# A change to a kernel

A Trainium2 kernel in raw Bass. Each change is traced through the code before it is run; then its result is given, and at the end why.

## The inputs

The reference program's inputs, by name, type and shape:

~~~text
x: float32 [128, 64, 128]
ctx_1024: float32 [128, 64, 128]
mask_Bx1xS2_ik1: int32 [128, 1, 64]
L0_attn_norm_w: float32 [128]
L0_attn_w_in: float32 [4624, 128]
L0_attn_conv_w: float32 [256, 4]
L0_attn_conv_b: float32 [256]
L0_attn_A_log: float32 [16]
L0_attn_dt_bias: float32 [16]
L0_attn_D_skip: float32 [256]
L0_attn_w_out: float32 [128, 256]
L0_attn_w_write: float32 [128, 128]
L0_attn_w_read: float32 [128, 128]
L0_attn_decay: float32 []
L0_xattn_Wq: float32 [128, 128]
L0_xattn_bq: float32 [128]
L0_xattn_Wk: float32 [128, 128]
L0_xattn_bk: float32 [128]
L0_xattn_Wv: float32 [128, 128]
L0_xattn_bv: float32 [128]
L0_xattn_Wo: float32 [128, 128]
L0_xattn_bo: float32 [128]
L0_xattn_g0: float32 [128]
L0_xattn_beta0: float32 [128]
L0_ffn_w1: float32 [512, 128]
L0_ffn_conv_w: float32 [512, 1, 3]
L0_ffn_conv_b: float32 [512]
L0_ffn_w2: float32 [128, 512]
~~~

## The kernel

This version passes the check below. Parts that the changes do not touch are left out, as marked.

~~~python
import concourse.bass as bass
from concourse import mybir
from contextlib import ExitStack
import numpy as np
F32 = mybir.dt.float32
BF16 = mybir.dt.bfloat16
F32R = mybir.dt.float32r
I32 = mybir.dt.int32
ALU = mybir.AluOpType
ACT = mybir.ActivationFunctionType
AX = mybir.AxisListType
D = 128
L = 64
SEQS = 128
GS = 8
T = 4
GT = GS * L
NG = SEQS // GS
H = 16
E = 16
HH = H // 2
JJ = 2
K_CONV = 4
FF = 512
FB = FF // 128
# ... lines 26 to 30 left out
MASKED = -1.0e30
LOOP_FROM, LOOP_TO = 4, 14
V_MOVES = H
MAGIC = 12582912.0
# ... lines 35 to 38 left out
        self.sem, self.per = sem, per_group
    def at(self, group, events):
        value = group * self.per + events
        return max(value, 0) if isinstance(value, int) else value
class Chain:
    def __init__(self, sem, per_group):
        self.sem, self.per, self.k = sem, per_group, 0
    def link(self, eng, group, ins):
        self.k = self.k % self.per + 1
        ins.then_inc(self.sem, 1)
        eng.wait_ge(self.sem, group * self.per + self.k)
A_XT, A_DT, A_VAL, A_GATE, A_VT, A_USES = 1, 2, (3, 4), (5, 6), 7, 8
C_K, C_VW, C_OUT, C_ST, C_VV, C_ACC, C_X1, C_Q, C_SC, C_EW, C_O = range(1, 12)
C_USES = C_O
D_XQ, D_H, D_U, D_QT, D_Y, D_USES = 1, 2, (6, 7, 10, 12), (8, 9, 13, 14), (11, 15), 15
def active(group):
    return not isinstance(group, int) or 0 <= group < NG
def build(nc, x, ctx_t, mask, norm_w, wb, wc, w_val, w_gate, w_dt, conv_w, conv_b, d_skip, a_log, dt_bias,
          w_out, w_write, w_read, decay, wq, bq, wk, bk, wv_t, bv, wo, bo, g0, beta0,
          w1_t, f_conv_w, f_conv_b, w2_t, ident,
          mask_lhs, mask_rhs, dec_lhs, dec_rhs, dec_sel, scan_keep, mem_exp, mem_mask, out):
    ctx = ExitStack()
    with ctx:
        def sb(name, shape, dt=F32):
            return ctx.enter_context(nc.sbuf_tensor(name, shape, dt))
        def pb(name):
            return ctx.enter_context(nc.psum_tensor(name, [128, 512], F32))
# ... lines 66 to 72 stand in the diff
        wvg_lo = sb("wvg_lo", [128, 2 * JJ, 128], F32R)
        wdt = sb("wdt", [128, DT_ROWS])
        cw = sb("cw", [128, JJ, K_CONV])
        cb = sb("cb", [128, JJ])
        dsk = sb("dsk", [128, JJ])
        neg_a = sb("neg_a", [DT_ROWS, 1])
        dtb = sb("dtb", [DT_ROWS, 1])
        keep = sb("keep", [DT_ROWS, GT])
        wout = sb("wout", [128, JJ, 128])
# ... lines 82 to 91 left out
        w1 = sb("w1", [128, FF], F32R)
# ... lines 93 to 117 left out
        v_bd = [sb(f"v_bd{i}", [128, GS, HH, 2 * E]) for i in range(2)]
        gT = [sb(f"gT{i}", [128, JJ, GT]) for i in range(2)]
        P = sb("P", [128, 2, H, HALF * L])
        decL = sb("decL", [128, GS, 128], BF16)
        decR = sb("decR", [128, HH, GS, L], BF16)
        selL = sb("selL", [128, 128], BF16)
        negR = sb("negR", [128, HH * L], BF16)
        sel = sb("sel", [DT_ROWS, HH + 2])
        Lm = sb("Lm", [128, 2, 512])
        ML = sb("ML", [128, 2, 512])
        yd = sb("yd", [128, JJ, HALF * L])
# ... lines 129 to 137 stand in the diff
        kT = sb("kT", [128, GT])
        vw = sb("vw", [128, T, 128])
        r1 = sb("r1", [128, T, 128])
        st_c = sb("st_c", [128, T, 6])
        mv_c = sb("mv_c", [128, T, 2])
        ve_c = sb("ve_c", [128, T])
        rs_c = sb("rs_c", [128, T])
        x1 = sb("x1", [128, T, 128])
        x1T = vv[:, :, :].rearrange("p t d -> p (t d)")
        qT = sb("qT", [128, GT])
        sc = sb("sc", [128, T, L])
        mx = sb("mx", [128, T])
# ... lines 150 to 152 left out
        o = sb("o", [128, T, 128])
        x2 = [sb(f"x2_{i}", [128, T, 128]) for i in range(2)]
        am = sb("am", [128, T])
        qs = sb("qs", [128, T])
        xq_hi = sb("xq_hi", [128, GT], F32R)
        xq_lo = sb("xq_lo", [128, GT], F32R)
        fa = sb("fa", [128, 2, GS, L])
        u = sb("u", [128, FB, GT])
        um = sb("um", [128, T])
# ... lines 162 to 168 stand in the diff
        mv_d = sb("mv_d", [128, T, 2])
        ve_d = sb("ve_d", [128, T])
        rs_d = sb("rs_d", [128, T])
        x3 = sb("x3", [128, T, 128])
        pP = [pb("pP0"), pb("pP1")]
        pA, pDec, pM, pY, pC, pD = (pb(n) for n in ("pA", "pDec", "pM", "pY", "pC", "pD"))
        s_head = sem("head_weights_loaded")
        s_w = sem("weights_loaded")
        s_later = sem("later_weights_loaded")
# ... lines 178 to 181 left out
        def sig(name, per):
            return Signal(sem(name), per)
# ... lines 184 to 202 left out
        dec_ready = sig("dec_ready", 2)
        p_mm = sig("p_mm", H)
        p_copied = sig("p_copied", H)
        dec_mm = sig("dec_mm", UNITS)
        L_ready = sig("L_ready", UNITS)
        m_mm = sig("m_mm", UNITS)
        ML_ready = sig("ML_ready", UNITS)
        y_mm = sig("y_mm", UNITS)
        yd_ready = sig("yd_ready", 2)
# ... lines 212 to 226 stand in the diff
        o2_ready = sig("o2_ready", 1)
        xq_ready = sig("xq_ready", 1)
        xq_hi_ready = sig("xq_hi_ready", 1)
        d_mm = sig("d_mm", D_USES)
        d_read = sig("d_read", D_USES)
        f_base = sig("f_base", FB)
        f_tanh = sig("f_tanh", FB)
        u_most_ready = sig("u_most_ready", FB - 1)
# ... lines 235 to 248 stand in the diff
        ch_u = Chain(sem("ch_u"), FB - 1)
        ch_o = Chain(sem("ch_o"), 1)
        ch_exp = Chain(sem("ch_exp"), 1)
        wb_s = P[:, 0, 0:8, :].rearrange("p a b -> p (a b)").rearrange("p (h d) -> p h d", d=128)
        wc_s = P[:, 1, 0:8, :].rearrange("p a b -> p (a b)").rearrange("p (h d) -> p h d", d=128)
        w_write_s, w_read_s, wvt_s, wo_s = (u[:, 0, 128 * k:128 * k + 128] for k in range(4))
        bv_s, decay_s, a_log_s = u[:, 1, 0:1], u[:, 1, 1:2], u[0:DT_ROWS, 1, 2:3]
        wvg = fa[:, 1, :, :].rearrange("p a b -> p (a b)").rearrange("p (k d) -> p k d", d=128)
# ... lines 257 to 264 left out
        loads = [
            (id_f[:, :], ident), (nw[:, :], norm_w), (wvg[:, 0:JJ, :], w_val), (wvg[:, JJ:2 * JJ, :], w_gate),
            (wdt[:, :], w_dt), (dtb[:, :], dt_bias), (a_log_s, a_log), (cw[:, :, :], conv_w),
            (cb[:, :], conv_b), (keep[:, :], scan_keep), (mask_lhs_s, mask_lhs), (mask_rhs_s, mask_rhs),
            (dec_lhs_s, dec_lhs), (dec_rhs_s, dec_rhs), (sel[:, :], dec_sel), (dsk[:, :], d_skip),
        ]
        later_loads = [
            (decay_s, rows(decay)), (w_write_s, w_write), (w_read_s, w_read), (wvt_s, wv_t), (wo_s, wo),
            (bv_s, bv), (w1_f, w1_t), (w2_f, w2_t), (mem_exp_s, mem_exp), (mem_mask_s, mem_mask),
# ... lines 274 to 279 stand in the diff
        POOL_SETUP, ACT_FIRST, ACT_SETUP, PE_SETUP = 10, 5, 9, 5
        DVE_FIRST, DVE_MIDDLE, DVE_SETUP = 7, 12, 29
        block = ctx.enter_context(nc.Block())
        def iterations(eng, body, weights_ready=None):
            for g in range(-1, LOOP_FROM):
                body(g, g % 2)
                if g == -1 and weights_ready:
                    weights_ready()
# ... lines 288 to 294 left out
        def flat(ap):
            return ap.rearrange("p a b -> p (a b)")
        def seqs(ap):
            return ap.rearrange("p (s l) -> p s l", l=L)
        def tiles(ap):
            return ap.rearrange("p (t d) -> p t d", d=128)
        def each_tile(row):
            return row.unsqueeze(1).broadcast_to([128, T, 128])
        @block.sync
        def _(sp):
            def load_x(n):
                if active(n):
                    sp.wait_ge(xs_ready.sem, xs_ready.at(n - 1, 1))
# ... lines 308 to 317 stand in the diff
                    sp.dma_start(ctxT[:, :], ctx_t[c]).then_inc(ctx_loaded.sem, 16)
            def move_v(n, par):
                if active(n):
                    for jj in range(JJ):
                        sp.wait_ge(vT_ready.sem, vT_ready.at(n, jj + 1))
                        for q in range(4):
                            for h2 in range(2):
                                hh = 4 * jj + q
                                sp.dma_start(v_nat[E * hh:E * hh + E, :, h2, :],
                                             seqs(vT[par][32 * q + E * h2:32 * q + E * h2 + E, jj, :]))\
                                  .then_inc(v_nat_ready.sem, 16)
            def store(d):
                if active(d):
                    sp.wait_ge(x3_ready.sem, x3_ready.at(d, 1))
                    sp.dma_start(out[d], x3[:, :, :]).then_inc(stored.sem, 16)
            sp.dma_start(wb_s, wb).then_inc(s_head, 16)
            load_x(0)
            for dst, src in loads[ON_ACT:]:
                sp.dma_start(dst, src).then_inc(s_w, 16)
            load_x(1)
            for dst, src in later_loads[ON_ACT:]:
                sp.dma_start(dst, src).then_inc(s_later, 16)
# ... lines 340 to 345 left out
            iterations(sp, body)
            sp.wait_ge(stored.sem, stored.at(NG - 1, 16))
        @block.gpsimd
        def _(pool):
# ... lines 350 to 360 left out
            def softplus_sum(n):
                pool.wait_ge(ln_ready.sem, ln_ready.at(n, 1))
                pool.tensor_tensor(z_dt[:, :], z_dt[:, :], sp_dt[:, :], ALU.add).then_inc(sp_ready.sem, 1)
            def cum_rest(n):
                pool.wait_ge(cum_hi_ready.sem, cum_hi_ready.at(n, 1))
                pool.tensor_tensor(cum[:, :], cum[:, :], cum3_f, ALU.subtract).then_inc(cum_rest_ready.sem, 1)
            def gate_y(g, par, half):
                if active(g):
# ... lines 369 to 372 left out
                    pool.tensor_tensor(Yg[:, :, lo:lo + HALF * L], yd[:, :, :],
                                       gT[par][:, :, lo:lo + HALF * L], ALU.mult)\
                        .then_inc(Yg_ready.sem, 1)
            def silu(chain, group, v, pre):
                chain.link(pool, group, pool.tensor_tensor(v, v, pre, ALU.mult))
                return pool.tensor_tensor(v, v, pre, ALU.add)
            def value_silu(n, par, jj):
                pool.wait_ge(val_tanh.sem, val_tanh.at(n, jj + 1))
                silu(ch_v, n, vT[par][:, jj, :], flat(conv[:, :, :])).then_inc(vT_ready.sem, 1)
            def ffn_silu(d, c):
                pool.wait_ge(f_tanh.sem, f_tanh.at(d, c + 1))
                silu(ch_u, d, u[:, c, :], flat(fa[:, c % 2, :, :])).then_inc(u_most_ready.sem, 1)
# ... lines 385 to 387 left out
            def x1_shifted(c):
                pool.wait_ge(x1_ready.sem, x1_ready.at(c, 1))
                pool.tensor_tensor(r1[:, :, :], x1[:, :, :], each_tile(beta_b[:, :]), ALU.add)\
                    .then_inc(x1b_ready.sem, 1)
            def attention_added(c):
                pool.wait_ge(on_ready.sem, on_ready.at(c, 1))
                ch_o.link(pool, c, pool.tensor_tensor(o[:, :, :], o[:, :, :], each_tile(g0_b[:, :]), ALU.mult))
                pool.wait_ge(x1b_ready.sem, x1b_ready.at(c, 1))
                pool.tensor_tensor(o[:, :, :], o[:, :, :], r1[:, :, :], ALU.add).then_inc(o2_ready.sem, 1)
# ... lines 397 to 408 left out
            pool.tensor_copy(decL[MASK_ROWS, :, :], mask_lhs_s.unsqueeze(1).broadcast_to([32, GS, 128]))\
# ... lines 410 to 442 left out
        def _(act):
# ... lines 444 to 448 left out
            for b in range(4):
                act.wait_ge(s_pe0, b + 1)
                act.activation(flat(G_hi[:, 4 * b:4 * b + 4, :]), pP[b % 2][:, :], ACT.Copy)\
# ... lines 452 to 455 left out
            def copy_p(n, half, pair):
                if not active(n):
                    return
                k = HH * half + pair
# ... lines 460 to 462 left out
                act.activation(flat(P[:, half, 2 * pair:2 * pair + 2, :]), pP[k % 2][:, :], ACT.Copy)\
# ... lines 464 to 468 left out
            def conv_bias(n, jj):
                act.wait_ge(a_mm.sem, a_mm.at(n, A_VAL[jj]))
                act.wait_ge(vT_ready.sem, vT_ready.at(n, jj))
                act.activation(conv[:, :, :], seqs(pA[:, :]), ACT.Identity,
                               bias=cb[:, jj:jj + 1], scale=cw[:, jj, K_CONV - 1:K_CONV])\
                   .then_inc(conv_base.sem, 1)
            def value_tanh(n, par, jj):
# ... lines 476 to 478 left out
                act.activation(vT[par][:, jj, :], flat(conv[:, :, :]), ACT.Tanh, scale=0.5)\
                   .then_inc(val_tanh.sem, 1)
            def norm_weight(n, par):
                act.wait_ge(a_mm.sem, a_mm.at(n, A_XT))
                act.wait_ge(m_mm.sem, m_mm.at(n - 2, UNITS))
                act.activation(xn_hi[par][:, :], pA[:, :], ACT.Copy, scale=nw[:, 0:1])
                act.activation(flat(xnT[par][:, :, :]), pA[:, :], ACT.Copy, scale=nw[:, 0:1])\
                   .then_inc(a_read.sem, 1)
            def rms_apply(n):
# ... lines 488 to 491 left out
                for t in range(T):
                    last = act.activation(xs[:, t, :], x_in[:, t, :], ACT.Copy, scale=rstd_a[:, t:t + 1])
                last.then_inc(xs_ready.sem, 1)
            def softplus_parts(n):
                act.wait_ge(a_mm.sem, a_mm.at(n, A_DT))
                act.wait_ge(cum_ready.sem, cum_ready.at(n - 1, 1))
                act.activation(z_dt[:, :], pA[0:DT_ROWS, :], ACT.Relu, bias=dtb[:, 0:1])
                act.activation(na_dt[:, :], pA[0:DT_ROWS, :], ACT.Abs, bias=dtb[:, 0:1]).then_inc(a_read.sem, 1)
            def softplus_log(n):
                act.wait_ge(a_read.sem, a_read.at(n, A_DT))
                ch_exp.link(act, n, act.activation(na_dt[:, :], na_dt[:, :], ACT.Exp, scale=-1.0))
                act.activation(sp_dt[:, :], na_dt[:, :], ACT.Ln, bias=1.0).then_inc(ln_ready.sem, 1)
# ... lines 504 to 507 left out
            def place_v(n, par, half):
                act.wait_ge(a_mm.sem, a_mm.at(n, A_VT + half))
                act.wait_ge(y_mm.sem, y_mm.at(n - 2, UNITS))
                for h2 in range(2):
                    rows_h2 = slice(64 * h2, 64 * h2 + 64)
                    last = act.activation(
                        v_bd[par][rows_h2, HALF * half:HALF * half + HALF, :, E * h2:E * h2 + E],
                        pA[rows_h2, :].rearrange("p (s h e) -> p s h e", s=HALF, h=HH), ACT.Copy)
                last.then_inc(a_read.sem, 1)
            def cum_high(n):
                act.wait_ge(run_ready.sem, run_ready.at(n, 1))
                act.wait_ge(dec_ready.sem, dec_ready.at(n - 1, 2))
                act.activation(cum[:, :], run_dt[:, :], ACT.Copy, scale=neg_a[:, 0:1])
                act.activation(cum3_f, run_dt[:, :], ACT.Copy, scale=neg_a[:, 0:1]).then_inc(cum_hi_ready.sem, 1)
            def cum_middle(n):
                act.wait_ge(cum_rest_ready.sem, cum_rest_ready.at(n, 1))
                act.activation(cum3_f[32:64], cum[32:64, :], ACT.Copy)
                act.activation(cum3_f[64:DT_ROWS], cum[64:DT_ROWS, :], ACT.Copy).then_inc(cum_mid_ready.sem, 1)
            def copy_xq_hi(d):
                act.wait_ge(d_mm.sem, d_mm.at(d, D_XQ))
                act.activation(xq_hi[:, :], pD[:, :], ACT.Copy).then_inc(xq_hi_ready.sem, 1)
            def ffn_bias(d, c):
                act.wait_ge(d_mm.sem, d_mm.at(d, D_H + c))
                if c >= 2:
                    act.wait_ge(u_most_ready.sem, u_most_ready.at(d, c - 1))
                act.activation(fa[:, c % 2, :, :], seqs(pD[:, :]), ACT.Identity,
                               bias=fcb[:, c:c + 1], scale=fcw[:, c, 1:2]).then_inc(f_base.sem, 1)
            def ffn_tanh(d, c):
                act.wait_ge(d_read.sem, d_read.at(d, D_H + c))
                act.activation(u[:, c, :], flat(fa[:, c % 2, :, :]), ACT.Tanh, scale=0.5)\
# ... lines 538 to 545 stand in the diff
                act.activation(qa[:, t % 2, :], qa[:, t % 2, :], ACT.Copy, scale=us[:, t:t + 1], bias=MAGIC)\
                   .then_inc(rounded.sem, 1)
            def copy_qT(d, t):
# ... lines 549 to 561 stand in the diff
                    last = act.activation(ew[mine, :, mine], sc[mine, :, :], ACT.Exp)
                last.then_inc(ew_ready.sem, 1)
            rms_apply(0)
            act.wait_ge(s_dve0, DVE_FIRST)
            def memory_mask():
                act.activation(decR[MASK_ROWS, :, :, :].rearrange("p h s l -> p (h s) l"),
                               mask_rhs_s.unsqueeze(1).broadcast_to([32, HH * GS, L]), ACT.Copy)\
                   .then_inc(s_act0, 1)
                act.wait_ge(s_later, LATER_LOADED)
                act.activation(e_decay, decay_s, ACT.Exp, scale=-1.0).then_inc(s_act0, 1)
                act.wait_ge(s_act0, ACT_FIRST + 2)
                act.activation(ln1p, e_decay, ACT.Ln, bias=1.0).then_inc(s_act0, 1)
# ... lines 574 to 577 left out
            def body(g, par):
                n, c, d, e = g + 1, g - 1, g - 2, g - 3
                A, B, C, Df, De = (active(k) for k in (n, g, c, d, e))
                for s in range(UNITS):
# ... lines 582 to 588 left out
                    if Df and s == 5:
# ... lines 590 to 593 left out
                    if Df:
# ... lines 595 to 602 left out
                    if C:
                        if s == 0:
                            copy_c(c, C_K, kT[:, :], pC[:, :], ACT.Identity, bias=bk_s[:, 0:1])
                        if s == 1:
                            copy_c(c, C_OUT, outT[:, 0:GT], pC[:, :])
                        if s == 2:
                            copy_c(c, C_VV, flat(vv[:, :, :]), pC[:, :])
                        if s == 4:
                            copy_c(c, C_X1, x1T, pC[:, :])
                        if s == 6:
                            copy_c(c, C_EW, flat(ewT[:, :, :]), pC[:, :])
                    if Df:
# ... lines 615 to 625 left out
                    if Df and s in (2, 3):
                        ffn_tanh(d, 2 * s - 4)
                    copy_p(pn, half, pair + 1)
                    if Df and s in (6, 7):
                        quant_hidden(d, s - 4)
                    if Df:
# ... lines 632 to 644 left out
                    if C:
                        if s == 0:
                            copy_c(c, C_VW, flat(vw[:, :, :]), pC[:, :])
                        if s == 4:
                            copy_c(c, C_Q, qT[:, :], pC[:, :], ACT.Identity, bias=bq_s[:, 0:1],
# ... lines 650 to 652 left out
                    if Df and s in (2, 3):
# ... lines 654 to 664 left out
        def _(dve):
            def stats(chain, group, src, st, mv):
                for t in range(T):
                    last = dve.bn_stats(st[:, t, :], src[:, t, :])
                chain.link(dve, group, last)
# ... lines 670 to 672 left out
                chain.link(dve, group, last)
            def rms_stats(n):
# ... lines 675 to 678 left out
                ch_z.link(dve, n, dve.tensor_tensor(ms_a[:, :], mv_a[:, :, 0], mv_a[:, :, 0], ALU.mult))
                dve.scalar_tensor_tensor(ms_a[:, :], ms_a[:, :], RMS_EPS, mv_a[:, :, 1], ALU.add, ALU.add)\
# ... lines 681 to 684 left out
            def step0(ins):
                done[0] += 1
                ins.then_inc(s_dve0, 1)
                dve.wait_ge(s_dve0, done[0])
            step0(dve.tensor_copy(flat(wvg_hi[:, :, :]), flat(wvg[:, :, :])))
            step0(dve.tensor_tensor(flat(wvg_lo[:, :, :]), flat(wvg[:, :, :]),
                                    flat(wvg_hi[:, :, :]).bitcast(F32), ALU.subtract))
            for b in range(4):
                dve.wait_ge(s_act0, b + 1)
                four = slice(4 * b, 4 * b + 4)
                step0(dve.tensor_tensor(flat(G_lo[:, four, :]), pP[b % 2][:, :],
                                        flat(G_hi[:, four, :]).bitcast(F32), ALU.subtract))
            dve.wait_ge(s_act0, ACT_FIRST)
            step0(dve.tensor_scalar(neg_a[:, :], neg_a[:, :], -1.0, None, ALU.mult))
            assert done[0] == DVE_FIRST
            dve.wait_ge(s_pool0, POOL_SETUP)
            def weight_sums():
                dve.wait_ge(s_later, LATER_LOADED)
                dve.wait_ge(s_act0, ACT_FIRST + 3)
                step0(dve.tensor_scalar(log_gamma, ln1p, -1.0, None, ALU.mult))
                step0(dve.memset(ones, 1.0))
                step0(dve.tensor_scalar(bv_cols, ones, bv_s, None, ALU.mult))
                step0(dve.tensor_reduce(ws[:, 0:1], w1_f, AX.X, ALU.add, apply_absolute_value=True))
# ... lines 708 to 715 stand in the diff
                dve.wait_ge(s_pe0, PE_SETUP)
                step0(dve.tensor_scalar(wmem[:, :], pC[:, 0:128], 0.5, None, ALU.mult))
                step0(dve.tensor_copy(wvo[:, :], pC[:, 128:256]))
                step0(dve.tensor_tensor(bo_b[:, :], pC[:, 256:384], bo_b[:, :], ALU.add))
                step0(dve.tensor_scalar(w_mean, pC[:, 384:386], 1.0 / (FF * D), 1e-5, ALU.mult, ALU.max))
                step0(dve.reciprocal(w_scale, w_mean))
                for k, w, dst in ((0, w1_f, w1[:, :]), (1, w2_f, w2[:, :, :].rearrange("p c n -> p (c n)"))):
                    step0(dve.tensor_scalar(w, w, ws[:, 2 + k:3 + k], MAGIC, ALU.mult, ALU.add))
                    step0(dve.tensor_scalar(w, w, MAGIC, 1.0, ALU.subtract, ALU.min))
                    step0(dve.tensor_scalar(dst, w, -1.0, None, ALU.max))
                step0(dve.tensor_scalar(flat(fcw[:, :, :]), flat(fcw[:, :, :]), ws[:, 0:1], None, ALU.mult))
                step0(dve.tensor_scalar(w2_dequant, ws[:, 1:2], 0.5, None, ALU.mult))
                assert done[0] == DVE_SETUP, done[0]
            def normalise(dst, src, mv, rs):
                for t in range(T):
                    last = dve.tensor_scalar(dst[:, t, :], src[:, t, :], mv[:, t, 0:1], rs[:, t:t + 1],
                                             ALU.subtract, ALU.mult)
                return last
            def split_xn(n, par):
                xn = flat(xnT[par][:, :, :])
                dve.wait_ge(a_read.sem, a_read.at(n, A_XT))
                dve.tensor_tensor(xn_lo[par][:, :], xn, xn_hi[par][:, :].bitcast(F32), ALU.subtract)\
                   .then_inc(xn_split.sem, 1)
            def conv_taps(n, jj):
                dve.wait_ge(conv_base.sem, conv_base.at(n, jj + 1))
                for back in range(1, K_CONV):
                    late = conv[:, :, back:]
                    ins = dve.scalar_tensor_tensor(
                        late, seqs(pA[:, :])[:, :, 0:L - back],
                        cw[:, jj, K_CONV - 1 - back:K_CONV - back], late, ALU.mult, ALU.add)
                    if back < K_CONV - 1:
                        ch_a.link(dve, n, ins)
                ins.then_inc(a_read.sem, 1)
            def running_sum(n):
                dve.wait_ge(sp_ready.sem, sp_ready.at(n, 1))
                dve.wait_ge(cum_hi_ready.sem, cum_hi_ready.at(n - 1, 1))
                dve.tensor_tensor_scan(run_dt[:, :], keep[:, :], z_dt[:, :], 0.0, ALU.mult, ALU.add)\
                   .then_inc(run_ready.sem, 1)
            def gate_silu(n, par, jj):
                dve.wait_ge(gate_tanh.sem, gate_tanh.at(n, jj + 1))
                dve.scalar_tensor_tensor(gT[par][:, jj, :], gT[par][:, jj, :], 1.0, pA[:, :], ALU.add, ALU.mult)\
                   .then_inc(a_read.sem, 1)
            def cum_low(n):
                low = slice(64, DT_ROWS)
                dve.wait_ge(cum_mid_ready.sem, cum_mid_ready.at(n, 1))
                dve.tensor_tensor(cum3_f[low], cum[low, :], cum3_f[low], ALU.subtract)\
                   .then_inc(cum_ready.sem, 1)
            def place_decay(n, half):
# ... lines 764 to 768 left out
                for hh in range(HH):
                    dve.tensor_scalar(decR[0:DT_ROWS, hh, mine, :], cum3[:, mine, :], sel[:, hh:hh + 1], None, ALU.mult)
                for h2 in range(2):
                    last = dve.tensor_scalar(decL[0:DT_ROWS, mine, L * h2:L * h2 + L], cum3[:, mine, :],
                                             sel[:, HH + h2:HH + h2 + 1], None, ALU.mult)
                last.then_inc(dec_ready.sem, 1)
            def decayed(g, s):
# ... lines 776 to 778 left out
                dve.tensor_tensor(ML[:, s % 2, :], pM[:, :], Lm[:, s % 2, :], ALU.mult)\
                   .then_inc(ML_ready.sem, 1)
            def add_skip(g, par, half):
                if not active(g):
                    return
                dve.wait_ge(y_mm.sem, y_mm.at(g, HALF * (half + 1)))
                dve.wait_ge(Yg_ready.sem, Yg_ready.at(g, half))
                w = HALF * L
                for jj in range(JJ):
                    last = dve.scalar_tensor_tensor(yd[:, jj, :], vT[par][:, jj, w * half:w * half + w],
                                                    dsk[:, jj:jj + 1], pY[:, w * jj:w * jj + w],
# ... lines 790 to 799 stand in the diff
                   .then_inc(c_read.sem, 1)
            def first_norm(c):
                dve.wait_ge(c_mm.sem, c_mm.at(c, C_ACC))
                dve.wait_ge(res_loaded.sem, res_loaded.at(c, 16))
                dve.wait_ge(o2_ready.sem, o2_ready.at(c - 1, 1))
                dve.scalar_tensor_tensor(flat(r1[:, :, :]), flat(x_res[:, :, :]), 2.0, pC[:, :],
                                         ALU.mult, ALU.add).then_inc(c_read.sem, 1)
                dve.wait_ge(c_read.sem, c_read.at(c, C_ACC))
                stats(ch_c, c, r1, st_c, mv_c)
                dve.tensor_scalar(ve_c[:, :], mv_c[:, :, 1], LN_EPS, None, ALU.add).then_inc(ve_ready.sem, 1)
# ... lines 810 to 825 stand in the diff
                ch_c.link(dve, c, dve.reciprocal(sw[:, :], sw[:, :]))
            def second_norm(c):
                dve.wait_ge(c_mm.sem, c_mm.at(c, C_O))
                dve.wait_ge(d_mm.sem, d_mm.at(c - 1, D_XQ))
                for t in range(T):
                    last = dve.scalar_tensor_tensor(o[:, t, :], pC[:, 128 * t:128 * t + 128], sw[:, t:t + 1],
                                                    bo_b[:, :], ALU.mult, ALU.add)
                last.then_inc(c_read.sem, 1)
                dve.wait_ge(c_read.sem, c_read.at(c, C_O))
                stats(ch_c, c, o, st_c, mv_c)
                dve.tensor_scalar(ve_c[:, :], mv_c[:, :, 1], LN_EPS, None, ALU.add).then_inc(ve_ready.sem, 1)
# ... lines 837 to 839 left out
            def third_norm(c):
                dve.wait_ge(o2_ready.sem, o2_ready.at(c, 1))
                stats(ch_c, c, o, st_c, mv_c)
                dve.tensor_scalar(ve_c[:, :], mv_c[:, :, 1], LN_EPS, None, ALU.add).then_inc(ve_ready.sem, 1)
            def third_apply(c, par):
                dve.wait_ge(rs_ready.sem, rs_ready.at(c, 3))
                ch_c.link(dve, c, normalise(x2[par], o, mv_c, rs_c))
            def quantise(c, par):
                ch_c.link(dve, c, dve.tensor_reduce(am[:, :], x2[par][:, :, :], AX.X, ALU.max,
                                                    apply_absolute_value=True))
                ch_c.link(dve, c, dve.tensor_scalar(am[:, :], am[:, :], 1e-5, 1.0 / 127.0, ALU.max, ALU.mult))
                ch_c.link(dve, c, dve.reciprocal(qs[:, :], am[:, :]))
                for t in range(T):
                    last = dve.tensor_scalar(o[:, t, :], x2[par][:, t, :], qs[:, t:t + 1], MAGIC,
                                             ALU.mult, ALU.add)
                ch_c.link(dve, c, last)
                for t in range(T):
                    last = dve.tensor_scalar(o[:, t, :], o[:, t, :], MAGIC, am[:, t:t + 1],
                                             ALU.subtract, ALU.mult)
                last.then_inc(xq_ready.sem, 1)
            def xq_low(d):
                dve.wait_ge(xq_hi_ready.sem, xq_hi_ready.at(d, 1))
                dve.tensor_tensor(xq_lo[:, :], pD[:, :], xq_hi[:, :].bitcast(F32), ALU.subtract)\
                   .then_inc(d_read.sem, 1)
            def ffn_taps(d, c):
                dve.wait_ge(f_base.sem, f_base.at(d, c + 1))
                h, acc = seqs(pD[:, :]), fa[:, c % 2, :, :]
                ch_d.link(dve, d, dve.scalar_tensor_tensor(acc[:, :, 1:], h[:, :, 0:L - 1], fcw[:, c, 0:1],
                                                           acc[:, :, 1:], ALU.mult, ALU.add))
                dve.scalar_tensor_tensor(acc[:, :, 0:L - 1], h[:, :, 1:], fcw[:, c, 2:3],
                                         acc[:, :, 0:L - 1], ALU.mult, ALU.add).then_inc(d_read.sem, 1)
            def ffn_silu(d, c):
                dve.wait_ge(f_tanh.sem, f_tanh.at(d, c + 1))
                dve.scalar_tensor_tensor(u[:, c, :], u[:, c, :], 1.0, flat(fa[:, c % 2, :, :]),
                                         ALU.add, ALU.mult).then_inc(u_last_ready.sem, 1)
            def hidden_scale(d, t):
                dve.wait_ge(d_read.sem, d_read.at(d, D_U[t]))
                ch_d.link(dve, d, dve.tensor_reduce(um[:, t:t + 1], qa[:, t % 2, :], AX.X, ALU.max,
                                                    apply_absolute_value=True))
# ... lines 879 to 890 stand in the diff
                dve.wait_ge(d_mm.sem, d_mm.at(d, D_Y[pair]))
                for k in range(2):
                    t = 2 * pair + k
                    last = dve.scalar_tensor_tensor(r3[:, t, :], pD[:, 128 * k:128 * k + 128], um[:, t:t + 1],
                                                    x2[par][:, t, :], ALU.mult, ALU.add)
                last.then_inc(d_read.sem, 1)
            def last_norm(d):
                dve.wait_ge(d_read.sem, d_read.at(d, D_USES))
                stats(ch_l, d, r3, st_d, mv_d)
                dve.tensor_scalar(ve_d[:, :], mv_d[:, :, 1], LN_EPS, None, ALU.add).then_inc(ve3_ready.sem, 1)
# ... lines 901 to 904 left out
            def body(g, par):
                n, c, d, e = g + 1, g - 1, g - 2, g - 3
                A, B, C, Df, De = (active(k) for k in (n, g, c, d, e))
# ... lines 908 to 913 left out
                if Df:
# ... lines 915 to 921 left out
                if Df:
                    third_apply(d, par)
                multiply_decay(1)
                if Df:
# ... lines 926 to 928 left out
                if Df:
# ... lines 930 to 935 left out
                if Df:
# ... lines 937 to 939 left out
                if Df:
                    ffn_taps(d, 1)
                multiply_decay(3)
                if Df:
# ... lines 944 to 946 left out
                if Df:
                    ffn_taps(d, 3)
                if Df:
                    ffn_silu(d, 3)
                if C:
                    first_apply(c)
                if A:
                    running_sum(n)
                multiply_decay(4)
# ... lines 956 to 963 stand in the diff
                    hidden_scale(d, 1)
                if De:
                    last_norm(e)
# ... lines 967 to 976 stand in the diff
                multiply_decay(6)
                if C:
                    softmax_sum(c)
                if Df:
# ... lines 981 to 988 stand in the diff
                place_decay(n, 0)
                multiply_decay(7)
                if Df:
# ... lines 992 to 999 stand in the diff
        @block.tensor
        def _(pe):
            pe.wait_ge(s_head, 32)
            for b in range(4):
                if b >= 2:
                    pe.wait_ge(s_dve0, 3 + b - 2)
                for k in range(4):
                    h = 4 * b + k
# ... lines 1008 to 1012 left out
            def weight_products():
# ... lines 1014 to 1016 left out
                pe.matmul(pC[:, 0:128], w_write_s, w_read_s, start=True, stop=True)
                pe.matmul(pC[:, 128:256], wvt_s, wo_s, start=True, stop=True)
                pe.matmul(pC[:, 256:384], bv_cols, wo_s, start=True, stop=True)
                pe.matmul(pC[:, 384:386], ones, ws[:, 0:2], start=True, stop=True).then_inc(s_pe0, 1)
# ... lines 1021 to 1025 left out
            def c_turn(c, use):
                pe.wait_ge(c_read.sem, c_read.at(c, use - 1))
# ... lines 1028 to 1033 left out
            def head_pair(n, par, half, pair):
                if not active(n):
                    return
                k = HH * half + pair
# ... lines 1038 to 1053 left out
            def scores(g, par, s):
                if s % HALF == 0:
                    pe.wait_ge(p_copied.sem, p_copied.at(g, HH * (s // HALF + 1)))
                pe.wait_ge(ML_ready.sem, ML_ready.at(g, s))
                l0 = (s % HALF) * L
                for h2 in range(2):
                    last = pe.matmul(pM[64 * h2:64 * h2 + 64, :], xnT[par][:, s, :],
                                     P[:, s // HALF, HH * h2:HH * h2 + HH, l0:l0 + L], start=True, stop=True)
                last.then_inc(m_mm.sem, 1)
            def head_values(g, par, s):
# ... lines 1064 to 1069 left out
                for hh in range(HH):
# ... lines 1071 to 1075 left out
            def transpose4(bank, src, ident_t):
                for t in range(T):
                    last = pe.transpose(bank[:, 128 * t:128 * t + 128], src[:, t, :], ident_t)
                return last
            def x_transposed(n):
                pe.wait_ge(xs_ready.sem, xs_ready.at(n, 1))
                a_turn(n, A_XT)
                transpose4(pA, xs, id_f[:, :]).then_inc(a_mm.sem, 1)
# ... lines 1084 to 1089 left out
            def project_dt(n, par):
                a_turn(n, A_DT)
                pe.matmul(pA[0:DT_ROWS, :], wdt[:, :], flat(xnT[par][:, :, :]), start=True, stop=True)\
                  .then_inc(a_mm.sem, 1)
            def v_transposed(n, half):
                pe.wait_ge(v_nat_ready.sem, v_nat_ready.at(n, 16 * V_MOVES))
                a_turn(n, A_VT + half)
                for k in range(HALF):
                    s = HALF * half + k
                    last = pe.transpose(pA[:, 128 * k:128 * k + 128], flat(v_nat[:, s, :, :]), id_f[:, :])
                last.then_inc(a_mm.sem, 1)
            def output_projection(c):
                pe.wait_ge(Yg_ready.sem, Yg_ready.at(c, 2))
                c_turn(c, C_OUT)
                pe.matmul(pC[:, :], wout[:, 0, :], Yg[:, 0, :], start=True, stop=False)
                pe.matmul(pC[:, :], wout[:, 1, :], Yg[:, 1, :], start=False, stop=True).then_inc(c_mm.sem, 1)
            def out_tile(t, later=0):
                return outT[:, 128 * t + later:128 * t + 128 + later]
            def bank(b, t):
                return b[:, 128 * t:128 * t + 128]
            def memory_scores(c):
                c_turn(c, C_ST)
                for t in range(T):
                    last = pe.matmul(bank(pC, t), out_tile(t), out_tile(t), start=True, stop=True)
                last.then_inc(c_mm.sem, 1)
            def memory_values(c):
                c_turn(c, C_VV)
                for t in range(T):
                    last = pe.matmul(bank(pC, t), out_tile(t, 1), wmem[:, :], start=True, stop=True)
                last.then_inc(c_mm.sem, 1)
            def keys(c):
                pe.wait_ge(ctx_loaded.sem, ctx_loaded.at(c, 16))
                c_turn(c, C_K)
                pe.matmul(pC[:, :], wk_s[:, :], ctxT[:, :], start=True, stop=True).then_inc(c_mm.sem, 1)
            def memory_read(c):
                c_turn(c, C_ACC)
                for t in range(T):
                    pe.matmul(bank(pC, t), out_tile(t), id_f[:, :], start=True, stop=False)
                    last = pe.matmul(bank(pC, t), SM[:, t, :], vv[:, t, :], start=False, stop=True)
                last.then_inc(c_mm.sem, 1)
            def context_values(c):
                c_turn(c, C_VW)
                for t in range(T):
                    last = pe.matmul(bank(pC, t), ctxT[:, 128 * t:128 * t + 128], wvo[:, :],
                                     start=True, stop=True)
                last.then_inc(c_mm.sem, 1)
            def x1_transposed(c):
                pe.wait_ge(x1_ready.sem, x1_ready.at(c, 1))
                c_turn(c, C_X1)
                transpose4(pC, x1, id_f[:, :]).then_inc(c_mm.sem, 1)
            def queries(c):
                c_turn(c, C_Q)
# ... lines 1142 to 1151 stand in the diff
                c_turn(c, C_EW)
                transpose4(pC, ew, id_f[:, :]).then_inc(c_mm.sem, 1)
            def attend(c):
                c_turn(c, C_O)
                for t in range(T):
                    last = pe.matmul(bank(pC, t), ewT[:, t, :], vw[:, t, :], start=True, stop=True)
                last.then_inc(c_mm.sem, 1)
            def quantised_transposed(d):
                pe.wait_ge(xq_ready.sem, xq_ready.at(d, 1))
                d_turn(d, D_XQ)
                transpose4(pD, o, id_f[:, :]).then_inc(d_mm.sem, 1)
            def ffn_up(d, c):
                d_turn(d, D_H + c)
                w = w1[:, 128 * c:128 * c + 128]
                pe.matmul(pD[:, :], w, xq_hi[:, :], start=True, stop=False)
                pe.matmul(pD[:, :], w, xq_lo[:, :], start=False, stop=True).then_inc(d_mm.sem, 1)
            def hidden_transposed(d, t):
                pe.wait_ge(u_most_ready.sem, u_most_ready.at(d, FB - 1))
                pe.wait_ge(u_last_ready.sem, u_last_ready.at(d, 1))
                d_turn(d, D_U[t])
                for c in range(FB):
# ... lines 1173 to 1183 stand in the diff
                d_turn(d, D_Y[pair])
                for k in range(2):
                    for c in range(FB):
                        last = pe.matmul(bank(pD, k), qiT[:, k, c, :], w2[:, c, :],
                                         start=(c == 0), stop=(c == FB - 1))
                last.then_inc(d_mm.sem, 1)
            def body(g, par):
                n, c, d, e = g + 1, g - 1, g - 2, g - 3
                A, B, C, Df, De = (active(k) for k in (n, g, c, d, e))
                for s in range(UNITS):
# ... lines 1194 to 1204 left out
                    if Df:
# ... lines 1206 to 1242 left out
                    if Df:
# ... lines 1244 to 1269 left out
        for chain in (ch_z, ch_a, ch_c, ch_d, ch_l, ch_v, ch_u, ch_o, ch_exp):
            assert chain.k == chain.per
def layouts(inp):
# ... lines 1273 to 1287 left out
    later = np.zeros((L, HH, L), np.float32)
    for m in range(L):
        later[m, :, :m] = MASKED
    first, others = slice(0, L // 2), slice(L // 2, L)
    dec_lhs = np.zeros((128, 2 * L), np.float32)
    dec_rhs = np.zeros((128, HH, L), np.float32)
    dec_lhs[MASK_ROWS], dec_rhs[MASK_ROWS] = eye[first], later[others]
    dec_sel = np.zeros((DT_ROWS, HH + 2), np.float32)
    for k in range(PARTS):
        for h in range(H):
            row, h2, hh = 32 * k + h, h // HH, h % HH
            dec_lhs[row, L * h2:L * h2 + L] = 1.0
            dec_rhs[row, hh] = -1.0
            dec_sel[row, hh] = dec_sel[row, HH + h2] = 1.0
# ... lines 1302 to 1308 left out
    return {
        "x": a["x"].reshape(NG, T, 128, D).transpose(0, 2, 1, 3),
        "ctx_t": a["ctx_1024"].reshape(NG, GT, D).transpose(0, 2, 1),
        "mask": a["mask_Bx1xS2_ik1"].reshape(NG, T, 2, L).transpose(0, 2, 1, 3),
# ... lines 1313 to 1340 left out
        "w2_t": a[ffn + "w2"].T.reshape(FB, 128, D).transpose(1, 0, 2).reshape(128, FF),
# ... lines 1342 to 1344 left out
        "dec_lhs": dec_lhs,
        "dec_rhs": dec_rhs.reshape(128, HH * L),
# ... lines 1347 to 1365 left out
~~~

## The check

Each version is built for the chip and then run in the instruction-level simulator with its race detector on. The run must end, and the outputs must be finite and agree with the reference within bounds. A version can fail by a data race, a semaphore race, a deadlock, NaN or inf, wrong values, a read of memory that it has not written, or a refusal by the build. The simulator fills memory that was never written with NaN and refuses most reads of bytes that still belong to an earlier tile.

## Change 1, to the kernel above

~~~diff
--- before.py
+++ after.py
@@ -66,7 +66,6 @@
         def sem(name):
             return ctx.enter_context(nc.semaphore(name))
         id_f = sb("id_f", [128, 128])
-        id_b = sb("id_b", [128, 128], BF16)
         G_hi = sb("G_hi", [128, H, 128], F32R)
         G_lo = sb("G_lo", [128, H, 128], F32R)
         wvg_hi = sb("wvg_hi", [128, 2 * JJ, 128], F32R)
@@ -129,9 +128,10 @@
         Yg = sb("Yg", [128, JJ, GT])
         x_res = sb("x_res", [128, T, 128])
         ctxT = sb("ctxT", [128, GT])
-        m_in = sb("m_in", [128, T, L], I32)
-        m01 = sb("m01", [128, T, L], BF16)
-        mneg = sb("mneg", [128, T, L])
+        m_in = sb("m_in", [2, T, L], I32)
+        m_rows = sb("m_rows", [2, T * L], BF16)
+        halves_f = sb("halves_f", [2, 128])
+        halves = sb("halves", [2, 128], BF16)
         outT = sb("outT", [128, GT + 1])
         SM = sb("SM", [128, T, 128])
         vv = sb("vv", [128, T, 128])
@@ -162,7 +162,6 @@
         us = sb("us", [128, T])
         ud = sb("ud", [128, T])
         qa = fa[:, :, :, :].rearrange("p k s l -> p k (s l)")
-        qi = sb("qi", [128, 2, FF], BF16)
         qiT = sb("qiT", [128, 2, FB, 128], BF16)
         r3 = sb("r3", [128, T, 128])
         st_d = sb("st_d", [128, T, 6])
@@ -212,15 +211,14 @@
         Yg_ready = sig("Yg_ready", 2)
         res_loaded = sig("res_loaded", 16)
         ctx_loaded = sig("ctx_loaded", 16)
-        m_loaded = sig("m_loaded", 32)
-        m01_ready = sig("m01_ready", 1)
+        m_loaded = sig("m_loaded", 16)
+        m_ready = sig("m_ready", 1)
         c_mm = sig("c_mm", C_USES)
         c_read = sig("c_read", C_USES)
         ve_ready = sig("ve_ready", 3)
         rs_ready = sig("rs_ready", 3)
         x1_ready = sig("x1_ready", 1)
         x1b_ready = sig("x1b_ready", 1)
-        sc_ready = sig("sc_ready", 1)
         ew_ready = sig("ew_ready", 1)
         sum_ready = sig("sum_ready", 1)
         on_ready = sig("on_ready", 1)
@@ -235,14 +233,13 @@
         u_last_ready = sig("u_last_ready", 1)
         rounded = sig("rounded", T)
         us_ready = sig("us_ready", T)
-        qi_ready = sig("qi_ready", T)
         ve3_ready = sig("ve3_ready", 1)
         rs3_ready = sig("rs3_ready", 1)
         x3_ready = sig("x3_ready", 1)
         stored = sig("stored", 16)
         ch_z = Chain(sem("ch_z"), 3)
         ch_a = Chain(sem("ch_a"), 4)
-        ch_c = Chain(sem("ch_c"), 15)
+        ch_c = Chain(sem("ch_c"), 14)
         ch_d = Chain(sem("ch_d"), 14)
         ch_l = Chain(sem("ch_l"), 2)
         ch_v = Chain(sem("ch_v"), JJ)
@@ -274,6 +271,7 @@
             (wout[:, :, :], w_out), (wq_s[:, :], wq), (wk_s[:, :], wk), (bq_s[:, :], bq), (bk_s[:, :], bk),
             (bo_b[:, :], rows(bo)), (g0_b[:, :], rows(g0)), (beta_b[:, :], rows(beta0)),
             (fcw[:, :, :], f_conv_w), (fcb[:, :], f_conv_b),
+            (halves_f[0:1, :], dec_lhs[0:1, :]), (halves_f[1:2, :], dec_lhs[HH:HH + 1, :]),
         ]
         LOADED, LATER_LOADED = 16 * len(loads), 16 * len(later_loads)
         ON_ACT = 8
@@ -308,10 +306,8 @@
                     sp.dma_start(x_in[:, :, :], x[n]).then_inc(x_loaded.sem, 16)
             def load_c(c):
                 if active(c):
-                    sp.wait_ge(m01_ready.sem, m01_ready.at(c - 1, 1))
-                    for s in range(2):
-                        row = mask[c, s].unsqueeze(0).broadcast_to([64, T, L])
-                        sp.dma_start(m_in[64 * s:64 * s + 64, :, :], row).then_inc(m_loaded.sem, 16)
+                    sp.wait_ge(m_ready.sem, m_ready.at(c - 1, 1))
+                    sp.dma_start(m_in[:, :, :], mask[c]).then_inc(m_loaded.sem, 16)
                     sp.wait_ge(c_read.sem, c_read.at(c - 1, C_ACC))
                     sp.dma_start(x_res[:, :, :], x[c]).then_inc(res_loaded.sem, 16)
                     sp.wait_ge(c_mm.sem, c_mm.at(c - 1, C_VW))
@@ -538,8 +534,6 @@
                    .then_inc(f_tanh.sem, 1)
             def copy_uT(d, t):
                 act.wait_ge(d_mm.sem, d_mm.at(d, D_U[t]))
-                if t >= 2:
-                    act.wait_ge(qi_ready.sem, qi_ready.at(d, t - 1))
                 act.activation(qa[:, t % 2, :], pD[:, :], ACT.Copy).then_inc(d_read.sem, 1)
             def quant_hidden(d, t):
                 act.wait_ge(us_ready.sem, us_ready.at(d, t + 1))
@@ -549,13 +543,13 @@
                 act.wait_ge(d_mm.sem, d_mm.at(d, D_QT[t]))
                 if t >= 2:
                     act.wait_ge(d_mm.sem, d_mm.at(d, D_Y[0]))
-                act.activation(flat(qiT[:, t % 2, :, :]), pD[:, 0:256].bitcast(BF16), ACT.Copy)\
+                act.activation(flat(qiT[:, t % 2, :, :]), pD[:, :], ACT.Copy, bias=-MAGIC)\
                    .then_inc(d_read.sem, 1)
             def copy_c(c, use, dst, src, func=ACT.Copy, **kw):
                 act.wait_ge(c_mm.sem, c_mm.at(c, use))
                 act.activation(dst, src, func, **kw).then_inc(c_read.sem, 1)
             def attention_exp(c):
-                act.wait_ge(sc_ready.sem, sc_ready.at(c, 1))
+                act.wait_ge(c_read.sem, c_read.at(c, C_SC))
                 act.wait_ge(c_mm.sem, c_mm.at(c - 1, C_EW))
                 for s in range(2):
                     mine = slice(64 * s, 64 * s + 64)
@@ -708,8 +702,8 @@
                 step0(dve.tensor_reduce(ws[:, 1:2], w2_f, AX.X, ALU.add, apply_absolute_value=True))
                 assert done[0] == DVE_MIDDLE
             def weights():
+                step0(dve.tensor_copy(halves[:, :], halves_f[:, :]))
                 step0(dve.tensor_scalar(bq_s[:, :], bq_s[:, :], float(D) ** -0.5, None, ALU.mult))
-                step0(dve.tensor_copy(id_b[:, :], id_f[:, :]))
                 step0(dve.tensor_scalar(wout[:, :, :], wout[:, :, :], 0.25, None, ALU.mult))
                 dve.wait_ge(s_act0, ACT_SETUP)
                 step0(dve.tensor_tensor(mem[:, :], mem[:, :], mem_mask_s, ALU.mult))
@@ -790,10 +784,9 @@
                                                     ALU.mult, ALU.add)
                 last.then_inc(yd_ready.sem, 1)
             def mask_values(c):
-                dve.wait_ge(m_loaded.sem, m_loaded.at(c, 32))
-                dve.tensor_scalar(m01[:, :, :], m_in[:, :, :], 0.0, None, ALU.not_equal)
-                dve.tensor_scalar(mneg[:, :, :], m_in[:, :, :], 0.0, -1.0e9, ALU.is_equal, ALU.mult)\
-                   .then_inc(m01_ready.sem, 1)
+                dve.wait_ge(m_loaded.sem, m_loaded.at(c, 16))
+                dve.tensor_scalar(m_rows[:, :], flat(m_in[:, :, :]), 0.0, MASKED, ALU.is_equal, ALU.mult)\
+                   .then_inc(m_ready.sem, 1)
             def memory_decay(c):
                 dve.wait_ge(c_mm.sem, c_mm.at(c, C_ST))
                 dve.tensor_tensor(SM[:, :, :], tiles(pC[:, :]), each_tile(mem[:, :]), ALU.mult)\
@@ -810,16 +803,12 @@
             def first_apply(c):
                 dve.wait_ge(rs_ready.sem, rs_ready.at(c, 1))
                 normalise(x1, r1, mv_c, rs_c).then_inc(x1_ready.sem, 1)
-            def mask_scores(c):
+            def below_maximum(c):
                 dve.wait_ge(c_mm.sem, c_mm.at(c, C_SC))
-                dve.tensor_tensor(flat(sc[:, :, :]), pC[:, 0:T * L], flat(m01[:, :, :]), ALU.mult)\
-                   .then_inc(c_read.sem, 1)
-                dve.wait_ge(c_read.sem, c_read.at(c, C_SC))
-                ch_c.link(dve, c, dve.tensor_tensor(flat(sc[:, :, :]), flat(sc[:, :, :]), flat(mneg[:, :, :]),
-                                                    ALU.add))
-                ch_c.link(dve, c, dve.tensor_reduce(mx[:, :], sc[:, :, :], AX.X, ALU.max))
-                dve.tensor_tensor(sc[:, :, :], sc[:, :, :], mx[:, :].unsqueeze(2).broadcast_to([128, T, L]),
-                                  ALU.subtract).then_inc(sc_ready.sem, 1)
+                masked = seqs(pC[:, 0:T * L])
+                ch_c.link(dve, c, dve.tensor_reduce(mx[:, :], masked, AX.X, ALU.max))
+                dve.tensor_tensor(sc[:, :, :], masked, mx[:, :].unsqueeze(2).broadcast_to([128, T, L]),
+                                  ALU.subtract).then_inc(c_read.sem, 1)
             def softmax_sum(c):
                 dve.wait_ge(ew_ready.sem, ew_ready.at(c, 1))
                 ch_c.link(dve, c, dve.tensor_reduce(sw[:, :], ew[:, :, :], AX.X, ALU.add))
@@ -879,12 +868,6 @@
                 ch_d.link(dve, d, dve.tensor_scalar(ud[:, t:t + 1], um[:, t:t + 1], 2e-5, 1.0 / 127.0,
                                                     ALU.max, ALU.mult))
                 dve.reciprocal(us[:, t:t + 1], ud[:, t:t + 1]).then_inc(us_ready.sem, 1)
-            def hidden_int(d, t):
-                dve.wait_ge(rounded.sem, rounded.at(d, t + 1))
-                if t >= 2:
-                    dve.wait_ge(d_mm.sem, d_mm.at(d, D_QT[t - 2]))
-                dve.tensor_scalar(qi[:, t % 2, :], qa[:, t % 2, :], MAGIC, None, ALU.subtract)\
-                   .then_inc(qi_ready.sem, 1)
             def ffn_residual(d, par, pair):
                 mine = slice(2 * pair, 2 * pair + 2)
                 ch_d.link(dve, d, dve.tensor_scalar(um[:, mine], ud[:, mine], w2_dequant, None, ALU.mult))
@@ -956,8 +939,6 @@
                 if Df:
                     hidden_scale(d, 0)
                 add_skip(g, par, 0)
-                if Df:
-                    hidden_int(d, 0)
                 if A:
                     gate_silu(n, 1 - par, 0)
                 if Df:
@@ -967,10 +948,8 @@
                 if first(g):
                     weights()
                 multiply_decay(5)
-                if Df:
-                    hidden_int(d, 1)
                 if C:
-                    mask_scores(c)
+                    below_maximum(c)
                 if A:
                     gate_silu(n, 1 - par, 1)
                 rms_stats(g + 2)
@@ -981,8 +960,6 @@
                     hidden_scale(d, 2)
                 if De:
                     last_apply(e)
-                if Df:
-                    hidden_int(d, 2)
                     ffn_residual(d, par, 0)
                 if A:
                     cum_low(n)
@@ -992,8 +969,6 @@
                     hidden_scale(d, 3)
                 if C:
                     second_norm(c)
-                if Df:
-                    hidden_int(d, 3)
                 if C:
                     second_apply(c)
             iterations(dve, body)
@@ -1142,10 +1117,12 @@
                 pe.matmul(pC[:, :], wq_s[:, :], x1T, start=True, stop=True).then_inc(c_mm.sem, 1)
             def attention_scores(c):
                 c_turn(c, C_SC)
+                pe.wait_ge(m_ready.sem, m_ready.at(c, 1))
+                pe.matmul(pC[:, 0:T * L], halves[:, :], m_rows[:, :], start=True, stop=False)
                 for s in range(GS):
                     part, t = s % 2, s // 2
                     last = pe.matmul(pC[64 * part:64 * part + 64, L * t:L * t + L], qT[:, L * s:L * s + L],
-                                     kT[:, L * s:L * s + L], start=True, stop=True)
+                                     kT[:, L * s:L * s + L], start=False, stop=(t == T - 1))
                 last.then_inc(c_mm.sem, 1)
             def weights_transposed(c):
                 pe.wait_ge(ew_ready.sem, ew_ready.at(c, 1))
@@ -1173,11 +1150,10 @@
                     last = pe.transpose(bank(pD, c), u[:, c, 128 * t:128 * t + 128], id_f[:, :])
                 last.then_inc(d_mm.sem, 1)
             def ints_transposed(d, t):
-                pe.wait_ge(qi_ready.sem, qi_ready.at(d, t + 1))
+                pe.wait_ge(rounded.sem, rounded.at(d, t + 1))
                 d_turn(d, D_QT[t])
-                half_bank = pD[:, 0:256].bitcast(BF16)
                 for c in range(FB):
-                    last = pe.transpose(bank(half_bank, c), qi[:, t % 2, 128 * c:128 * c + 128], id_b[:, :])
+                    last = pe.transpose(bank(pD, c), qa[:, t % 2, 128 * c:128 * c + 128], id_f[:, :])
                 last.then_inc(d_mm.sem, 1)
             def ffn_down(d, pair):
                 pe.wait_ge(d_read.sem, d_read.at(d, D_QT[2 * pair + 1]))
~~~

### Trace

**Step 1. Hunks in order.**
- `id_b` is removed.
- `m_in` shrinks to [2,T,L]. `m01` and `mneg` are replaced by `m_rows`, `halves_f` and `halves`.
- `qi` is removed.
- `m_loaded` goes 32→16 per group, `m01_ready` becomes `m_ready`, and `sc_ready` and `qi_ready` are removed. `ch_c` goes 15→14, and `ch_d` stays 14.
- Two row loads are appended to `later_loads`.
- `load_c` issues one mask DMA.
- `copy_uT` loses its wait. `copy_qT` reads all of `pD` with `bias=-MAGIC`. `attention_exp` waits on `c_read`.
- `weights()` swaps the `id_b` copy for a `halves` copy.
- `mask_values` writes `m_rows`, and `mask_scores` becomes `below_maximum`.
- `hidden_int` and its four calls leave the DVE.
- PE adds a mask matmul to `attention_scores`, and `ints_transposed` reads `qa`.

**Step 2. Mask load and rows.** The layout reshapes to (NG,T,2,L) and transposes to (NG,2,T,L), so `mask[c]` is [2,4,64] and matches `m_in`. One DMA adds 16, and `m_loaded.at(c, 16)` asks for 16c+16. `m_rows` is [2,256], and the flattened `m_in` is [2,256]. The counts agree.

**Step 3. `halves`.** `dec_lhs` row 0 comes from k=0, h=0, h2=0: ones in columns 0..63. Row 8 has h2=1: ones in columns 64..127. The matmul therefore puts mask row 0 on output partitions 0..63 and row 1 on 64..127, as `part, t = s % 2, s // 2` needs. `LATER_LOADED` is computed from the list length. In `weights()` one step0 leaves and one enters, so 29 holds. The guard that makes PE wait for setup is in left-out lines.

**Step 4. Does the score group accumulate properly?** The first matmul has `start=True` over pC[:, 0:256] on 128 partitions. By the Trainium skill's PSUM page it clears the bank's bits over all four quadrants and sets those of the written columns. The eight score matmuls with `start=False` then add. The t=3 pair carries stop, once for each partition half. Scores plus about -1e30 stay finite. A wholly masked row becomes equal values, which minus their maximum give 0, so it is uniform as before. The values hold.

**Step 5. Can `m_rows` be overwritten while PE reads it?** `below_maximum(c)` waits for `c_mm.at(c, C_SC)`, attached to the last score matmul. The next `mask_values(c+1)` comes after that on the DVE. `m_in` is guarded by `m_ready.at(c - 1, 1)`. Both DVE reads of pC precede `c_read`, so PE's turn for C_EW cannot overwrite it. `sc` is rewritten only after `softmax_sum` of the previous group, which waited for `ew_ready`. The old code had two `ch_c` links here and the new one has one, so 15 becomes 14.

**Step 6. `qa` reuse.** `copy_uT(d,2)` writes slot 0, last read by the transposes of use D_QT[0]=8. It waits for use D_U[2]=10, and matmuls complete in program order on PE. For t=3 the numbers are 12 against 9. The next group's `ffn_bias` waits for use 2 of that group, beyond 14. The old `qi_ready` wait is covered by these numbers.

**Step 7. Values of the integer path.** `qa` holds MAGIC+n in fp32. A fp32 transpose keeps the dtype, and `bias=-MAGIC` gives n exactly, small enough for bf16. pD's 512 fp32 columns fill one 2 KiB bank and match `qiT[:, slot, c, :]`.

**Step 8. What do the removed calls leave in the DVE body?** For t=0, 1 and 3 the whole pair `if Df: hidden_int(...)` is removed. For t=2 the diff removes `if Df:` and `hidden_int(d, 2)`, but `ffn_residual(d, par, 0)` stays with its indentation. The text is now:
`if De:` / `last_apply(e)` / `ffn_residual(d, par, 0)`.
The residual's guard has thus changed from `Df` (d=g-2 active) to `De` (e=g-3 active).

**Step 9. First trips by hand.** At g=1, d=-1 and e=-2, so neither block runs. At g=2, d=0 is active and e=-1 is not. The DVE does `hidden_scale(0,2)` and skips `ffn_residual(0, 0, 0)`. That call holds the `last.then_inc(d_read.sem, 1)` for use D_Y[0]=11. Uses 1 to 10 can give `d_read` ten increments. The DVE then reaches `hidden_scale(0,3)`, which waits for `d_read.at(0, D_U[3])` = 12.

**Step 10. Can anything else raise `d_read` to 12?** The next use is 12, `hidden_transposed(0,3)`, behind `d_turn(d, D_U[t])`. The body of `d_turn` is left out, while its sibling prints `pe.wait_ge(c_read.sem, c_read.at(c, use - 1))`. On the same form PE waits for 11 while the count is 10. PE then issues no D_U[3] matmul, ACT makes no copy, and the DVE stays at 12. All three stop.

**Step 11. Does the hang depend on the unseen `d_turn`?** No. `ch_d` has 4 tap links, 8 scale links and 2 residual links, of which `um` gives one per pair, 14 in all. Group 0 now gives 13, so k=13. In g=3 the first tap link of d=1 sets k=14 and waits for 1·14+14=28, while the semaphore has reached 14. That wait can never be met either.

**Step 12. Would the build catch it?** `Df` holds for g=2..17 and `De` for g=3..18, so the number of residual calls over the straight-line trips is unchanged. The loop trips have both guards true. The final `assert chain.k == chain.per` therefore still sees whole multiples of 14. The build does not notice.

**Step 13. Weighing.** The mask matmul, the narrower mask buffers and the fp32 transposes all close. The re-guarded residual is certain on every schedule and is met at g=2, before any output of group 0. No race or wrong value precedes it in the printed lines. The forecast is a hang, with PE, ACT and DVE waiting on `d_read`.

Verdict before the run: it deadlocks (chance of passing: 3 in 100).

### Result

The version deadlocked.

~~~text
DeadlockException: Deadlock detected!
simulate(): machine quiescent with 46 timeline(s) still parked — deadlock:
  core 0 I-1401: parked on SemWait { wait: SyncWait { sync_type: semaphore, id: 152, ant_name: Some("d_mm"), wait_mode: sem_ge_imm, wait_value: Some(12), wait_reg: None }, receive_overhead_ns: 8 }
  core 0 I-176: parked on SemWait { wait: SyncWait { sync_type: semaphore, id: 111, ant_name: Some("xs_ready"), wait_mode: sem_ge_imm, wait_value: Some(5), wait_reg: None }, receive_overhead_ns: 0 }
  core 0 I-3253: parked on SemWait { wait: SyncWait { sync_type: semaphore, id: 153, ant_name: Some("d_read"), wait_mode: sem_ge_imm, wait_value: Some(12), wait_reg: None }, receive_overhead_ns: 7 }
  core 0 I-503: parked on SemWait { wait: SyncWait { sync_type: semaphore, id: 142, ant_name: Some("ve_ready"), wait_mode: sem_ge_imm, wait_value: Some(5), wait_reg: None }, receive_overhead_ns: 35 }
  core 0 I-6307: parked on SemWait { wait: SyncWait { sync_type: semaphore, id: 153, ant_name: Some("d_read"), wait_mode: sem_ge_imm, wait_value: Some(11), wait_reg: None }, receive_overhead_ns: 29 }
[cut]
~~~

## Trying a fix

Step 8 found this fault; steps 9 and 10 give its chain. In the cut message, `d_read` at 12 matches `hidden_scale(0, 3)`, `d_mm` at 12 matches `copy_uT(0, 3)`, and `d_read` at 11 is likely `d_turn`. The repair restores `if Df:` before `ffn_residual(d, par, 0)`.

~~~diff
--- before.py
+++ after.py
@@ -961,4 +961,5 @@
                 if De:
                     last_apply(e)
+                if Df:
                     ffn_residual(d, par, 0)
                 if A:
~~~

At g=2, `Df` now admits the residual, so `d_read` reaches 11, PE can issue use 12, and `ch_d` gets its 14 links for group 0. The three other `hidden_int` removals took whole pairs. No buffer or count changes. The remaining risk is a fault hidden behind the hang in the mask accumulation, the fp32 integer transposes or the left-out setup waits; the printed counts and orders there close, so passing is likely. Chance of passing: 90 in 100.

The patched version passed the check.

The pass confirms that the restored `if Df:` ends the deadlock and that group 0's residual is issued; it does not test each of the other hunks alone, and the patched version was not run on a chip. The patch cures the fault and gives up no part of the change. The cause's `d_turn` and the forecast's setup waits rest on left-out lines. No other printed guard needs mending.

## Why change 1 failed

The rule comes from the code and the message: a `wait_ge` whose increments are never issued does not end. Before the change, the `if Df:` that `hidden_int(d, 2)` shared with `ffn_residual(d, par, 0)` let that call issue its `d_read` increment whenever d was active; the change left the call under `if De:`, which is false at g=2. A chip would hang too (not run), since the Trainium skill's page on debugging hangs lists unsatisfiable semaphore waits as a cause.

The trace in hindsight. Step 8 decided it by rereading the indentation left after the deletions, and steps 9 and 10 followed it to the counts for PE and the DVE. Step 10 names no number for ACT, but its missing `D_U[3]` matmul fits ACT's wait on `d_mm`.

One detail of step 13 is false: it has ACT waiting on `d_read` with PE and the DVE, while the wait that fits ACT is on `d_mm`.

Step 10 rested on the left-out `d_turn`, and the message supports its reading. Step 3 left open the guard of PE's setup, and step 12's trips after the loop are partly left out; the finished build bears out its assert. The wait for 28 in step 11 was never reached. The patched version, which differs only in the restored guard, supports the closures in steps 2 to 7.

To carry over. When a change deletes a guarded call from a list of `if` blocks, check which guard each remaining call now stands under. Then run the first trip in which the old and new guards differ and count the increments that the skipped call carried.
